# A change to a kernel

A Trainium2 kernel in Tile for eight cores. Each change is traced through the code before it is run; then its result is given, and at the end why.

## The inputs

From the reference program:

~~~python
kernel_name = 'mk_cond_resid_d2_seqx_r4_da0455'
~~~

The reference program's inputs, by name, type and shape, before any split over the cores:

~~~text
x: bfloat16 [2, 1024, 256]
cond_1024: bfloat16 [2, 256]
L0_cond_Wx: bfloat16 [256, 1024]
L0_cond_Wh: bfloat16 [256, 1024]
L0_cond_b: bfloat16 [1024]
L1_cond_W_router: bfloat16 [8, 512]
L1_cond_router_bias: bfloat16 [8]
L1_cond_s_w1: bfloat16 [2, 512, 256]
L1_cond_s_w3: bfloat16 [2, 512, 256]
L1_cond_s_w2: bfloat16 [2, 256, 512]
L1_cond_r_w1: bfloat16 [8, 256, 256]
L1_cond_r_w2: bfloat16 [8, 256, 256]
~~~

## The kernel

This version passes the check below.

~~~python
import concourse.bass as bass
from concourse import mybir
from concourse.masks import make_identity
AF = mybir.ActivationFunctionType
OP = mybir.AluOpType
F32 = mybir.dt.float32
BF = mybir.dt.bfloat16
K = 7
LOW = 5
W = 24
NBS = (76, 76, 64, 64)
STARTS = (0, 76, 152, 216)
NBLK = 4
NT = 280
NEG = -29952.0
ALL = ("core_a", "core_b", "hbm")
GROUP = [list(range(8))]
def input_shard_spec():
    return {
        "L1_cond_r_w1": (ALL, None, None),
        "L1_cond_r_w2": (ALL, None, None),
        "L1_cond_s_w1": ("core_a", ("core_b", "hbm"), None),
        "L1_cond_s_w3": ("core_a", ("core_b", "hbm"), None),
        "L1_cond_s_w2": ("core_a", None, ("core_b", "hbm")),
    }
def kernel(tc, ins, outs):
    nc = tc.nc
    out = outs[0][:, :, :]
    ins = {k: v[tuple(slice(None) for _ in v.shape)] for k, v in ins.items()}
    x = ins["x"].flatten_outer_dims()
    cond = ins["cond_1024"]
    ET = mybir.EngineType
    spid = nc.sync.partition_id()
    own = nc.s_assert_within(spid * 256, 0, 1792, skip_runtime_bounds_check_because="rank is 0 to 7")
    with (
        tc.sbuf_pool(name="sb", bufs=1) as sb,
        tc.psum_pool(name="ps", bufs=1) as pp,
    ):
        def bank(i, dt=F32):
            return pp.tile([128, 512 if dt == F32 else 1024], dt, name=f"bank{i}", tag=f"p{i}")
        xs = sb.tile([128, 2, 256], BF, name="xs")
        xs2 = sb.tile([W, 256], BF, name="xs2")
        wx = sb.tile([128, 2, 1024], BF, name="wx")
        wh = sb.tile([128, 2, 1024], BF, name="wh")
        cT = sb.tile([128, 2], BF, name="cT")
        wxv = ins["L0_cond_Wx"].rearrange("(k p) m -> p k m", p=128)
        whv = ins["L0_cond_Wh"].rearrange("(k p) m -> p k m", p=128)
        dum = sb.tile([1, 1], F32, name="dum")
        nc.gpsimd.memset(dum[:], 0.0)
        c2 = sb.tile([128, 2, 2], BF, name="c2")
        with tc.manual_schedule(engines={ET.Activation}):
            nc.scalar.dma_start(out=wx[:, :, 0:512], in_=wxv[:, :, 0:512])
            with nc.allow_non_contiguous_dma(reason="512 elements"):
                nc.scalar.dma_start(out=c2[:].rearrange("p b k -> p (b k)"), in_=cond.flatten().rearrange("(j p) -> p j", p=128))
            nc.scalar.activation(out=dum[:], in_=dum[:], func=AF.Sigmoid)
        warm = sb.tile([128, 512], BF, name="warm")
        nc.vector.memset(warm[:], 0.0)
        bw = sb.tile([128, 1024], BF, name="bw")
        nc.vector.memset(bw[:], 0.0)
        nc.vector.memset(bw[32:33, 256:512], NEG)
        nc.vector.memset(bw[64:65, 512:768], NEG)
        nc.scalar.dma_start(out=bw[0:1, :], in_=ins["L0_cond_b"][None, :])
        nc.scalar.dma_start(out=wx[:, :, 512:1024], in_=wxv[:, :, 512:1024])
        nc.sync.dma_start(out=xs[:], in_=x[bass.ds(own, 256), :].rearrange("(t p) d -> p t d", p=128))
        off = ((spid % 4 + 3) // 4) * W
        row0 = nc.s_assert_within(spid * 256 - off, 0, 1792, skip_runtime_bounds_check_because="rank is 0 to 7")
        nc.sync.dma_start(out=xs2[:], in_=x[bass.ds(row0, W), :])
        nc.sync.dma_start(out=wh[:], in_=whv)
        vpid = nc.vector.partition_id()
        rw1 = sb.tile([128, 2, 256], BF, name="rw1")
        rw2 = sb.tile([128, 2, 256], BF, name="rw2")
        sw1 = sb.tile([128, 256], BF, name="sw1")
        sw3 = sb.tile([128, 256], BF, name="sw3")
        sw2 = sb.tile([128, 2, 128], BF, name="sw2")
        nc.sync.dma_start(out=rw1[:], in_=ins["L1_cond_r_w1"].rearrange("o (k p) d -> p (o k) d", p=128))
        nc.sync.dma_start(out=rw2[:], in_=ins["L1_cond_r_w2"].rearrange("o (k p) d -> p (o k) d", p=128))
        nc.sync.dma_start(out=sw1[:], in_=ins["L1_cond_s_w1"].flatten_outer_dims())
        nc.sync.dma_start(out=sw3[:], in_=ins["L1_cond_s_w3"].flatten_outer_dims())
        nc.sync.dma_start(out=sw2[:], in_=ins["L1_cond_s_w2"].rearrange("o (k p) h -> p (o k) h", p=128))
        wr = sb.tile([8, 512], BF, name="wr")
        nc.sync.dma_start(out=wr[:], in_=ins["L1_cond_W_router"])
        rb = sb.tile([128, 8], BF, name="rb")
        nc.sync.dma_start(out=rb[:], in_=ins["L1_cond_router_bias"].partition_broadcast(128))
        ident = sb.tile([128, 128], BF, name="ident")
        make_identity(nc, ident[:])
        pw0 = bank(7)
        for _ in range(8):
            nc.tensor.matmul(pw0[:], lhsT=warm[:, 0:128], rhs=warm[:], start=True, stop=True)
        first8 = sb.tile([128, 8], F32, name="first8")
        nc.vector.memset(first8[:], 0.0)
        nc.vector.memset(first8[:, 0:1], 1.0)
        nc.vector.memset(first8[:, 4:5], 1.0)
        rr = [sb.tile([128, 96], BF, name=f"rr{i}") for i in range(2)]
        for i in range(2):
            nc.vector.memset(rr[i][:], 0.0)
            nc.vector.memset(rr[i][0:1, :], 1.0)
        nc.vector.tensor_copy(out=rr[0][32:33, W:W + 1], in_=first8[32:33, bass.ds(vpid, 1)])
        nc.vector.tensor_copy(out=rr[0][64:65, W - 1:W], in_=first8[64:65, bass.ds(vpid, 1)])
        h0T = sb.tile([128, 2], BF, name="h0T")
        order = {ET.PE, ET.Activation, ET.DVE}
        xT = sb.tile([128, 2, NT], BF, name="xT")
        with tc.manual_schedule(engines=order):
            for k in range(2):
                pX = bank(6 + k, BF)
                ks = slice(k * 128, (k + 1) * 128)
                for t in range(2):
                    nc.tensor.transpose(pX[:, W + t * 128:W + (t + 1) * 128], xs[:, t, ks], ident[:])
                nc.tensor.transpose(pX[:, 0:W], xs2[:, ks], ident[:W, :W])
                if k == 0:
                    nc.vector.tensor_copy(out=xT[:, k, :], in_=pX[:, 0:NT])
                else:
                    nc.scalar.copy(out=xT[:, k, :], in_=pX[:, 0:NT])
            nc.vector.tensor_copy(out=cT[:].rearrange("p (o k) -> p o k", o=1), in_=c2[:, bass.ds(vpid // 4, 1), :])
            nc.vector.tensor_scalar(out=h0T[:], in0=cT[:], scalar1=first8[:, bass.ds(vpid, 1)], scalar2=None, op0=OP.mult)
        mine = sb.tile([128, 14 * 128], BF, name="mine")
        every = sb.tile([128, 8, 14 * 128], BF, name="every")
        wrT = sb.tile([128, 4, 8], BF, name="wrT")
        wrF = sb.tile([128, 2, 8], F32, name="wrF")
        blocks = []
        for k in range(2):
            for j in range(2):
                blocks.append(rw1[:, j, k * 128:(k + 1) * 128])
        for k in range(2):
            for j in range(2):
                blocks.append(rw2[:, j, k * 128:(k + 1) * 128])
        for src in (sw1, sw3):
            for k in range(2):
                blocks.append(src[:, k * 128:(k + 1) * 128])
        for j in range(2):
            blocks.append(sw2[:, j, :])
        def prep(g):
            if g == 4:
                pR = bank(6, BF)
                for k in range(4):
                    nc.tensor.transpose(pR[:, k * 8:(k + 1) * 8], wr[:, k * 128:(k + 1) * 128], ident[:8, :8])
                nc.vector.tensor_copy(out=wrT[:].rearrange("p a b -> p (a b)"), in_=pR[:, 0:32])
                nc.vector.tensor_copy(out=wrF[:].rearrange("p a b -> p (a b)"), in_=pR[:, 0:16])
                with tc.collective(replica_groups=GROUP, shared_outs=[every[:]], sems=1) as cc:
                    (recv,) = cc.sems
                    inc = cc.remote_dma_broadcast_einops(every[:], mine[:], remote_sem=recv, repeat="R p f -> S p R f")
                    cc.wait_inc(recv, inc, acquire=[every[:]])
                return
            pW = bank(7 - g % 2, BF)
            lo, hi = (0, 4, 8, 11)[g], (4, 8, 11, 14)[g]
            for j in range(lo, hi):
                nc.tensor.transpose(pW[:, (j - lo) * 128:(j - lo + 1) * 128], blocks[j], ident[:])
            nc.vector.tensor_copy(out=mine[:, lo * 128:hi * 128], in_=pW[:, 0:(hi - lo) * 128])
        pb_ = [bank(b) for b in range(6)]
        def chunk(b, m):
            if m < 6:
                return pb_[b], m * NBS[b]
            return pb_[4 + b // 2], (b % 2) * 2 * NBS[0] + (m - 6) * NBS[b]
        def opens(b, m):
            return m == 0 or (m == 6 and b in (0, 2))
        hl = [sb.tile([128, 2, NT], BF, name=f"hl{i}") for i in range(2)]
        hb = [sb.tile([128, 2, NT], F32, name=f"hb{i}") for i in range(2)]
        db = [sb.tile([128, 2, NT + 1], BF, name=f"db{i}") for i in range(2)]
        for d in db:
            nc.vector.memset(d[:, :, 0:1], 0.0)
        tl = {}
        for nm, w, lead in (("gi", 2, 0), ("gg", 2, 0), ("fo", 4, 1), ("uu", 2, 1), ("tch", 2, 0)):
            for b in range(NBLK):
                for dt in (BF, F32):
                    tl[nm, b, dt] = sb.tile([128, w, NBS[b] + lead], dt, name=f"{nm}{b}{'l' if dt == BF else 'f'}")
        cb = [sb.tile([128, 2, NBS[b] + 1], F32, name=f"cb{b}") for b in range(NBLK)]
        for dt in (BF, F32):
            for b in range(NBLK):
                nc.gpsimd.memset(tl["fo", b, dt][:, 0:2, 0:1], 0.0)
            nc.gpsimd.memset(tl["uu", 0, dt][:, :, 0:1], 0.0)
        def hist(it):
            return hl[it % 2] if it <= LOW else hb[it % 2]
        def front(it, b):
            c0, n = STARTS[b], NBS[b]
            dt = BF if it <= LOW else F32
            gi, gg, fo, uu = (tl[nm, b, dt] for nm in ("gi", "gg", "fo", "uu"))
            chs = (6, 7, 0, 1, 2, 3, 4, 5) if it > 1 or b else (0, 1, 2, 3, 6, 7, 4, 5)
            if it == 2 and b == 0:
                for m in chs:
                    pt, p0 = chunk(b, m)
                    for k in range(2):
                        nc.tensor.matmul(pt[:, p0 + W:p0 + W + 1], lhsT=wh[:, k, m * 128:(m + 1) * 128], rhs=h0T[:, k:k + 1], start=False, stop=False, skip_group_check=True)
            for m in chs:
                pt, p0 = chunk(b, m)
                o_ap = pt[:, p0:p0 + n]
                ms = slice(m * 128, (m + 1) * 128)
                if it == 1:
                    for k in range(2):
                        nc.tensor.matmul(o_ap, lhsT=wx[:, k, ms], rhs=xT[:, k, c0:c0 + n], start=(k == 0 and opens(b, m)), stop=False, skip_group_check=True)
                    nc.tensor.matmul(o_ap, lhsT=bw[:, ms], rhs=rr[min(b, 1)][:, 0:n], start=False, stop=False, skip_group_check=True)
                else:
                    d = db[(it - 1) % 2]
                    for k in range(2):
                        nc.tensor.matmul(o_ap, lhsT=wh[:, k, ms], rhs=d[:, k, c0:c0 + n], start=False, stop=(it == K and k == 1), skip_group_check=True)
            pg, p0 = chunk(b, 6)
            nc.scalar.activation(out=gg[:], in_=pg[:, p0:p0 + 2 * n].rearrange("p (a n) -> p a n", a=2), func=AF.Tanh)
            nc.scalar.activation(out=gi[:], in_=pb_[b][:, 0:2 * n].rearrange("p (a n) -> p a n", a=2), func=AF.Sigmoid)
            nc.scalar.activation(out=fo[:, :, 1:], in_=pb_[b][:, 2 * n:6 * n].rearrange("p (a n) -> p a n", a=4), func=AF.Sigmoid)
        def update(it, b):
            n = NBS[b]
            dt = BF if it <= LOW else F32
            gi, gg, fo, uu = (tl[nm, b, dt] for nm in ("gi", "gg", "fo", "uu"))
            nc.vector.tensor_tensor(out=uu[:, :, 1:], in0=gi[:], in1=gg[:], op=OP.mult)
            if b > 0:
                nc.gpsimd.tensor_copy(out=uu[:, :, 0:1], in_=cb[b - 1][:, :, NBS[b - 1]:NBS[b - 1] + 1])
        def scan(it, b):
            dt = BF if it <= LOW else F32
            fo, uu = tl["fo", b, dt], tl["uu", b, dt]
            nc.vector.tensor_tensor_scan(out=cb[b][:].rearrange("p a n -> p (a n)"), data0=fo[:, 0:2, :].rearrange("p a n -> p (a n)"), data1=uu[:].rearrange("p a n -> p (a n)"), initial=0.0, op0=OP.mult, op1=OP.add)
        x2 = sb.tile([128, 2, 256], BF, name="x2")
        x2f = sb.tile([128, 2, 256], F32, name="x2f")
        def back_act(it, b):
            nc.scalar.activation(out=tl["tch", b, BF if it <= LOW else F32][:], in_=cb[b][:, :, 1:], func=AF.Tanh)
        def hidden(it, b):
            c0, n = STARTS[b], NBS[b]
            dt = BF if it <= LOW else F32
            fo, tch = tl["fo", b, dt], tl["tch", b, dt]
            h = hist(it)[:, :, c0:c0 + n]
            if it == 1:
                dn = db[it % 2][:, :, c0 + 1:c0 + n + 1]
                nc.vector.tensor_tensor(out=dn, in0=fo[:, 2:4, 1:], in1=tch[:], op=OP.mult)
                nc.gpsimd.tensor_copy(out=h, in_=dn)
            else:
                nc.vector.tensor_tensor(out=h, in0=fo[:, 2:4, 1:], in1=tch[:], op=OP.mult)
        def delta(it, b):
            c0, n = STARTS[b], NBS[b]
            h = hist(it)[:, :, c0:c0 + n]
            if it == 1:
                return
            if it < K:
                (nc.gpsimd if it == K - 1 else nc.vector).tensor_tensor(out=db[it % 2][:, :, c0 + 1:c0 + n + 1], in0=h, in1=hist(it - 1)[:, :, c0:c0 + n], op=OP.subtract)
            else:
                lo = max(c0, W)
                src = (xT[:, :, lo:c0 + n], hist(it)[:, :, lo:c0 + n])
                (nc.vector if b > 1 else nc.gpsimd).tensor_tensor(out=x2[:, :, lo - W:c0 + n - W], in0=src[0], in1=src[1], op=OP.add)
                nc.gpsimd.tensor_tensor(out=x2f[:, :, lo - W:c0 + n - W], in0=src[0], in1=src[1], op=OP.add)
        slots = [(it, b) for it in range(1, K + 1) for b in range(NBLK)]
        iota = sb.tile([128, 8], F32, name="iota")
        for e in range(8):
            nc.gpsimd.memset(iota[:, e:e + 1], float(e))
        iota_b = iota[:].rearrange("p (o e) -> p o e", o=1).to_broadcast([128, 2, 8])
        s = sb.tile([128, 2, 8], F32, name="s")
        th = sb.tile([128, 2, 8], F32, name="th")
        gates = sb.tile([128, 2, 8], F32, name="gates")
        hall = sb.tile([128, 2, 8, 128], BF, name="hall")
        fin = [sb.tile([128, 256], BF, name=f"fin{t}") for t in range(2)]
        allf = [sb.tile([128, 8, 256], BF, name=f"allf{t}") for t in range(2)]
        nb = [0]
        def rot():
            b_ = (0, 1, 6, 7, 2, 3)[nb[0] % 6]
            nb[0] += 1
            return bank(b_)
        def first_layer(dst, t, srcs):
            for q, pair in enumerate(srcs):
                for k in range(2):
                    nc.tensor.matmul(dst[:, q * 128:(q + 1) * 128], lhsT=pair[k], rhs=x2[:, k, t * 128:(t + 1) * 128], start=(q == 0 and k == 0), stop=(k == 1), skip_group_check=True)
        sh = {}
        def shared(t, g):
            pa, pb = rot(), rot()
            first_layer(pa, t, [[every[:, r, (8 + k) * 128:(9 + k) * 128] for k in range(2)] for r in range(4 * g, 4 * g + 4)])
            first_layer(pb, t, [[every[:, r, (10 + k) * 128:(11 + k) * 128] for k in range(2)] for r in range(4 * g, 4 * g + 4)])
            sl = sb.tile([128, 512], F32, name=f"sl{t}{g}")
            t1 = sb.tile([128, 512], F32, name=f"t1{t}{g}")
            nc.scalar.activation(out=sl[:], in_=pa[:], func=AF.Sigmoid)
            nc.vector.scalar_tensor_tensor(out=t1[:], in0=pa[:], scalar=0.125, in1=sl[:], op0=OP.mult, op1=OP.mult)
            sh[t, g] = pb, t1
        def glu(t, g):
            pb, t1 = sh[t, g]
            nc.vector.tensor_tensor(out=hall[:, t, 4 * g:4 * g + 4, :].rearrange("p a n -> p (a n)"), in0=pb[:], in1=t1[:], op=OP.mult)
        def router(t):
            ts = slice(t * 128, (t + 1) * 128)
            o_ap = pr[:, t * 8:(t + 1) * 8]
            for k in range(2):
                nc.tensor.matmul(o_ap, lhsT=cT[:, k:k + 1].to_broadcast([128, 128]), rhs=wrT[:, 2 + k, :], start=(t == 0 and k == 0), stop=False, skip_group_check=True)
            for k in range(2):
                nc.tensor.matmul(o_ap, lhsT=x2f[:, k, ts], rhs=wrF[:, k, :], start=False, stop=(k == 1), skip_group_check=True)
        def gate():
            nc.scalar.activation(out=s[:].rearrange("p a b -> p (a b)"), in_=pr[:, 0:16], func=AF.Sigmoid)
            sel = sb.tile([128, 2, 8], F32, name="sel")
            nc.vector.tensor_tensor(out=sel[:], in0=s[:], in1=rb[:].rearrange("p (o e) -> p o e", o=1).to_broadcast([128, 2, 8]), op=OP.add)
            mx = sb.tile([128, 2, 8], F32, name="mx")
            ix = sb.tile([128, 2, 8], mybir.dt.uint32, name="ix")
            for t in range(2):
                nc.vector.max(out=mx[:, t, :], in_=sel[:, t, :])
            for t in range(2):
                nc.vector.max_index(out=ix[:, t, :], in_max=mx[:, t, :], in_values=sel[:, t, :])
            ixf = sb.tile([128, 2, 2], F32, name="ixf")
            nc.vector.tensor_copy(out=ixf[:], in_=ix[:, :, 0:2])
            m0 = sb.tile([128, 2, 8], F32, name="m0")
            m1 = sb.tile([128, 2, 8], F32, name="m1")
            g = nc.gpsimd
            nc.vector.tensor_tensor(out=m0[:], in0=iota_b, in1=ixf[:, :, 0:1].to_broadcast([128, 2, 8]), op=OP.is_equal)
            nc.vector.tensor_tensor(out=m1[:], in0=iota_b, in1=ixf[:, :, 1:2].to_broadcast([128, 2, 8]), op=OP.is_equal)
            g.tensor_tensor(out=m0[:], in0=m0[:], in1=m1[:], op=OP.add)
            g.tensor_tensor(out=s[:], in0=s[:], in1=m0[:], op=OP.mult)
            d4 = sb.tile([128, 2, 4], F32, name="d4")
            d2 = sb.tile([128, 2, 2], F32, name="d2")
            den = sb.tile([128, 2, 1], F32, name="den")
            g.tensor_tensor(out=d4[:], in0=s[:, :, 0:4], in1=s[:, :, 4:8], op=OP.add)
            g.tensor_tensor(out=d2[:], in0=d4[:, :, 0:2], in1=d4[:, :, 2:4], op=OP.add)
            g.tensor_tensor(out=den[:], in0=d2[:, :, 0:1], in1=d2[:, :, 1:2], op=OP.add)
            r = sb.tile([128, 2, 1], F32, name="r")
            g.tensor_scalar(out=r[:], in0=den[:], scalar1=1e-9, scalar2=None, op0=OP.add)
            ok = sb.tile([128, 2, 1], F32, name="ok")
            g.tensor_scalar(out=ok[:], in0=den[:], scalar1=1e-9, scalar2=0.25, op0=OP.is_gt, op1=OP.mult)
            half = sb.tile([128, 2, 1], F32, name="half")
            g.tensor_scalar(out=half[:], in0=ok[:], scalar1=-0.5, scalar2=0.125, op0=OP.mult, op1=OP.add)
            g.tensor_tensor(out=m0[:], in0=m0[:], in1=half[:].to_broadcast([128, 2, 8]), op=OP.mult)
            return m0, r, ok
        def gate2(m0, r, ok):
            g = nc.gpsimd
            ri = sb.tile([128, 2, 1], F32, name="ri")
            nc.vector.reciprocal(out=ri[:], in_=r[:])
            g.tensor_tensor(out=r[:], in0=ri[:], in1=ok[:], op=OP.mult)
            g.tensor_tensor(out=s[:], in0=s[:], in1=r[:].to_broadcast([128, 2, 8]), op=OP.mult)
            g.tensor_tensor(out=gates[:], in0=s[:], in1=m0[:], op=OP.add)
        ges = {}
        def routed(t, g):
            ph = rot()
            first_layer(ph, t, [[every[:, e, k * 256 + j * 128:k * 256 + (j + 1) * 128] for k in range(2)] for e in (2 * g, 2 * g + 1) for j in range(2)])
            ge = sb.tile([128, 2, 2, 128], BF, name=f"ge{t}{g}")
            nc.scalar.activation(out=ge[:].rearrange("p e j n -> p (e j n)"), in_=ph[:], func=AF.Gelu)
            ges[t, g] = ge
        def base(t):
            o_ap = po[:, t * 256:(t + 1) * 256]
            for k in range(2):
                nc.tensor.matmul(o_ap[:, k * 128:(k + 1) * 128], lhsT=x2[:, k, t * 128:(t + 1) * 128], rhs=ident[:], start=(t == 0 and k == 0), stop=False, skip_group_check=True)
            for r in range(8):
                nc.tensor.matmul(o_ap, lhsT=hall[:, t, r, :], rhs=every[:, r, 12 * 128:14 * 128], start=False, stop=(r == 7), skip_group_check=True)
            nc.scalar.copy(out=base_sb[t][:], in_=o_ap)
        base_sb = [sb.tile([128, 256], F32, name=f"base{t}") for t in range(2)]
        acc = {}
        def second(t, g):
            py2 = rot()
            for i in range(2):
                e = 2 * g + i
                for j in range(2):
                    nc.tensor.matmul(py2[:, i * 256:(i + 1) * 256], lhsT=ges[t, g][:, i, j, :], rhs=every[:, e, 512 + j * 256:512 + (j + 1) * 256], start=(i == 0 and j == 0), stop=(j == 1), skip_group_check=True)
            for i in range(2):
                e = 2 * g + i
                y, ge = py2[:, i * 256:(i + 1) * 256], gates[:, t, e:e + 1]
                a = acc[t, e] = sb.tile([128, 256], F32, name=f"acc{t}{e}")
                if e in (1, 3, 5):
                    nc.scalar.activation(out=a[:], in_=y, func=AF.Copy, scale=ge)
                    if e > 1:
                        nc.gpsimd.tensor_tensor(out=a[:], in0=a[:], in1=acc[t, e - 2][:], op=OP.add)
                else:
                    prev = {0: base_sb[t], 2: acc.get((t, 0)), 4: acc.get((t, 2)), 6: acc.get((t, 4)), 7: acc.get((t, 5))}[e]
                    nc.vector.scalar_tensor_tensor(out=a[:], in0=y, scalar=ge, in1=prev[:], op0=OP.mult, op1=OP.add)
            if g == 3:
                nc.vector.tensor_tensor(out=fin[t][:], in0=acc[t, 6][:], in1=acc[t, 7][:], op=OP.add)
        outv = out.flatten_outer_dims().rearrange("(r t p) d -> t p r d", t=2, p=128)
        def finish(t):
            with tc.collective(replica_groups=GROUP, shared_outs=[allf[t][:]], sems=1) as cc:
                (recv,) = cc.sems
                inc = cc.remote_dma_broadcast_einops(allf[t][:], fin[t][:], remote_sem=recv, repeat="R p f -> S p R f")
                cc.wait_inc(recv, inc, acquire=[allf[t][:]])
            nc.sync.dma_start(out=outv[t], in_=allf[t][:])
        pd = bank(7)
        with tc.manual_schedule(engines=order):
            for i, (it, b) in enumerate(slots):
                front(it, b)
                if i:
                    back_act(*slots[i - 1])
                back = slots[i - 2] if i > 1 else None
                if back and back[0] > LOW:
                    update(it, b)
                    hidden(*back)
                    scan(it, b)
                    delta(*back)
                else:
                    if back:
                        hidden(*back)
                    update(it, b)
                    if back:
                        delta(*back)
                    scan(it, b)
                if 5 <= i < 9:
                    prep(i - 5)
                if i == 10:
                    prep(4)
            for _ in range(5):
                nc.tensor.matmul(pd[:], lhsT=warm[:, 0:128], rhs=warm[:], start=True, stop=True)
            back_act(*slots[-1])
            for sl_ in slots[-2:]:
                hidden(*sl_)
                delta(*sl_)
            pr = bank(4)
            po = bank(5)
            shared(0, 0)
            shared(0, 1)
            glu(0, 0)
            router(0)
            router(1)
            gt = gate()
            glu(0, 1)
            shared(1, 0)
            gate2(*gt)
            shared(1, 1)
            glu(1, 0)
            glu(1, 1)
            routed(0, 0)
            routed(0, 1)
            base(0)
            routed(0, 2)
            second(0, 0)
            routed(0, 3)
            second(0, 1)
            routed(1, 0)
            second(0, 2)
            routed(1, 1)
            second(0, 3)
            finish(0)
            base(1)
            routed(1, 2)
            second(1, 0)
            routed(1, 3)
            second(1, 1)
            second(1, 2)
            second(1, 3)
            finish(1)
~~~

## The check

Each version is built for the chip and then run in the instruction-level simulator with its race detector on. The run must end, and the outputs must be finite and agree with the reference within bounds. A version can fail by a data race, a semaphore race, a deadlock, NaN or inf, wrong values, a read of memory that it has not written, or a refusal by the build. The simulator fills memory that was never written with NaN and refuses most reads of bytes that still belong to an earlier tile. Tile gives a tile its slot at its first write; tiles of one tag take their slots in the order in which the code first writes them, while other ready work may be reordered; a deadlock over slots is found when the kernel is built.

## Change 1, to the kernel above

~~~diff
--- before.py
+++ after.py
@@ -232,8 +232,9 @@
                 lo = max(c0, W)
                 src = (xT[:, :, lo:c0 + n], hist(it)[:, :, lo:c0 + n])
                 (nc.vector if b > 1 else nc.gpsimd).tensor_tensor(out=x2[:, :, lo - W:c0 + n - W], in0=src[0], in1=src[1], op=OP.add)
-                nc.gpsimd.tensor_tensor(out=x2f[:, :, lo - W:c0 + n - W], in0=src[0], in1=src[1], op=OP.add)
         slots = [(it, b) for it in range(1, K + 1) for b in range(NBLK)]
+        for c0, n in ((W, 128), (W + 128, 128)):
+            nc.gpsimd.tensor_tensor(out=x2f[:, :, c0 - W:c0 + n - W], in0=xT[:, :, c0:c0 + n], in1=hist(K)[:, :, c0:c0 + n], op=OP.add)
         iota = sb.tile([128, 8], F32, name="iota")
         for e in range(8):
             nc.gpsimd.memset(iota[:, e:e + 1], float(e))
~~~

### Trace

1. The diff in order.
- Hunk part one deletes the GpSimd `tensor_tensor` in `delta` that wrote `x2f[:, :, lo - W:c0 + n - W]` from `src` for it = 7, one per block b.
- Hunk part two adds, after `slots = ...`, a Python loop over `(24, 128)` and `(152, 128)` with two GpSimd adds into `x2f`, reading `xT` and `hist(K)`.
- No pool tag, PSUM bank, semaphore or shape declaration changes.

2. Index coverage of the new adds. Trip 1: c0 = 24, n = 128, output columns 0:128, inputs 24:152. Trip 2: c0 = 152, output columns 128:256, inputs 152:280. NT = 280, so both inputs stay inside `xT` and `hb`. The old blocks were lo = 24 for b = 0 (columns 0:52), 76 for b = 1 (52:128), 152 for b = 2 (128:192) and 216 for b = 3 (192:256). Both sets tile 0:256 exactly. Coverage closes.

3. Operand legality. `x2f` is F32 in SBUF, `xT` is BF in SBUF, `hist(7)` is F32 in SBUF. The removed instruction used the same dtypes, and the Trainium skill's PSUM page only bars GpSimd from PSUM, which none of these touches. All have 128 partitions and shape [128, 2, 128]. This closes.

4. Names at the insertion point. `W` and `K` are module constants, `hist` is defined before `front`, and `x2f` is allocated before `back_act`. The loop variables `c0` and `n` live in `kernel`; `front`, `update`, `hidden` and `delta` assign their own where they use them. No Python error arises.

5. Who writes `xT` before the read? The first `tc.manual_schedule(engines=order)` block contains `nc.vector.tensor_copy(out=xT[:, k, :], ...)` for k = 0 and `nc.scalar.copy(out=xT[:, k, :], ...)` for k = 1. Both stand earlier in the code and cover columns 0:280, so this operand is written.

6. Who writes `hist(K)` before the read? `hist(7)` evaluates `hl[...] if it <= LOW else hb[it % 2]`; 7 > 5, so it is `hb[1]`. The candidate writers are in `hidden`: `nc.vector.tensor_tensor(out=h, in0=fo[:, 2:4, 1:], in1=tch[:], op=OP.mult)`. For it = 1 to 5, h lies in `hl`. For it = 6, h lies in `hb[0]`. Only it = 7 writes `hb[1]`.

7. When are those calls made? `hidden` is only defined above the new lines; it is called in the last `with tc.manual_schedule(engines=order):` block. The slot list has 28 entries. At i = 26 the back slot is `slots[24]` = (7, 0), at i = 27 it is (7, 1), and `slots[-2:]` gives (7, 2) and (7, 3) after the loop. All four come after the two new adds in the code. The new loop is not in a function, so its instructions are traced immediately, once, at that earlier point.

8. Could some earlier fill cover `hb[1]`? The memsets go to `dum`, `warm`, `bw`, `first8`, `rr`, `db[:, :, 0:1]`, `fo[:, 0:2, 0:1]` and `uu[:, :, 0:1]`. None names `hb`. So the first access to `hb[1]` is a read.

9. Could the scheduler delay the adds until the it = 7 writes land? Dependencies are drawn from the access history in code order. A read traced before the write can only make the later write wait on the read (WAR), never the read on the write. GpSimd is outside `order`, so its work may be reordered, but not past that edge. The suspicion stands: the adds consume bytes of a tile with no writer, and since a slot is given at first write, the tile has not even a slot of its own by then.

10. Remaining places. The `x2` add stays in `delta` with its operands, so the experts' input is intact. `router` reads `x2f[:, k, ts]` at both t; its only producers are now the two early adds, so the dependency is ordered but the data lacks h of iteration 7. The removed instruction had no explicit wait or increment attached, so no wait is orphaned. If the read were let through, the NaN fill would reach the router scores, a later symptom of the same fault.

11. Weighing. Ranges, dtypes, engines and space hold. The single fault is certain on every schedule: `in1=hist(K)[:, :, c0:c0 + n]` reads `hb[1]` before `hidden(7, b)` exists in the program order. NaN in the router would come only after it, and a race is unlikely because the WAR edge orders the pair. The forecast is a refused read of never-written memory, met at the first new add.

Verdict before the run: it reads memory that it has not written, or goes out of bounds (chance of passing: 2 in 100).

### Result

The version read memory that it had not written, or went out of bounds.

~~~text
concourse.bass_interp.WorkerFailure: Worker process crashed during simulation: 1 (exit code 1), 2 (exit code 1), 3 (exit code 1), 4 (exit code 1), 5 (exit code 1), 6 (exit code 1), 7 (exit code 1), 8 (exit code 1)
Worker 1 raised RuntimeError: Attempt to read data for sbuf tensor hb1_199 (id: 35) accessed memory that's uninitialized
(The other workers' errors are in this exception's `raised`, and on stderr.)
~~~

## Trying a fix

Step 9, resting on steps 6 to 8, found this fault: `hb1_199` in the message is `hb[1]`, which is `hist(K)`. The repair must trace both adds after all four `hidden(7, b)` calls and before `router(0)`; just ahead of `pr = bank(4)` keeps the two 128-column adds.

~~~diff
--- before.py
+++ after.py
@@ -234,6 +234,4 @@
                 (nc.vector if b > 1 else nc.gpsimd).tensor_tensor(out=x2[:, :, lo - W:c0 + n - W], in0=src[0], in1=src[1], op=OP.add)
         slots = [(it, b) for it in range(1, K + 1) for b in range(NBLK)]
-        for c0, n in ((W, 128), (W + 128, 128)):
-            nc.gpsimd.tensor_tensor(out=x2f[:, :, c0 - W:c0 + n - W], in0=xT[:, :, c0:c0 + n], in1=hist(K)[:, :, c0:c0 + n], op=OP.add)
         iota = sb.tile([128, 8], F32, name="iota")
         for e in range(8):
@@ -386,4 +384,6 @@
                 hidden(*sl_)
                 delta(*sl_)
+            for c0, n in ((W, 128), (W + 128, 128)):
+                nc.gpsimd.tensor_tensor(out=x2f[:, :, c0 - W:c0 + n - W], in0=xT[:, :, c0:c0 + n], in1=hist(K)[:, :, c0:c0 + n], op=OP.add)
             pr = bank(4)
             po = bank(5)
~~~

The adds now follow every write of `hb[1]`, so Tile makes them wait for blocks 0 and 1 and for blocks 2 and 3, and `router` waits for them. Columns 0:256 of `x2f` are still covered once with the same values. GpSimd is outside `order`, so no engine order is closed into a cycle, and no tile or bank is added. Only a fault hidden by the early stop remains, which looks unlikely. Chance of passing: 96 in 100.

The patched version passed the check.

The pass confirms that the cause was the place of the two adds and that no second fault in the check lay behind it; the patched version was not run on a chip. The patch cures the fault and keeps the two 128-column adds. It adds no order beyond the data's own. Another place would be `delta` itself, with one add after block 1 and one after block 3. So the text before the patch asked too much: the first add reads columns 24:152 and needs only the writes of blocks 0 and 1 traced before it, not all four `hidden(7, b)` calls; the second needs those of blocks 2 and 3. The two hunks were tested only together.

## Why change 1 failed

Tile draws its dependencies from the accesses in the order of the code, so a read traced before its writer has nothing to wait for; the rule comes from Tile's access tracking. Before the change each add stood in `delta`, called after `hidden` for the same block, and that order protected it. On a chip, by the code, the add would take whatever bytes were there, and the router would work from `x2f` without iteration 7's result; that is not run.

The trace in hindsight. The forecast was right. Steps 6 to 8 decided it and hold: the `hb[1]` parity, the late calls of `hidden`, and no fill covering the tile. The result settles step 9's doubt: the read was not delayed until the writes, and it stopped the run before NaN reached the router scores. Step 11 expected the first of the two adds to be met, but the message does not tell them apart. The coverage in step 2 is borne out by the patched version, which passed with the same two ranges.

To carry over. When an instruction is moved earlier in the code, for instance out of a helper that is called later, check that every operand's writer has already been traced in code order at the new place, not merely that the helper's definition stands above it.
